# A change to a kernel

A Trainium2 kernel in raw Bass. Each change is traced through the code before it is run; then its result is given, and at the end why.

## The inputs

From the reference program:

~~~python
kernel_name = 'mk_gnn_preln_d4_gnn_r16_04ef42'
~~~

The reference program's inputs, by name, type and shape:

~~~text
x: float32 [3125, 64]
src: int32 [100000]
dst: int32 [100000]
edge_attr_64: float32 [100000, 64]
L0_gnn_Wl: float32 [64, 64]
L0_gnn_Wr: float32 [64, 64]
L0_gnn_att: float32 [1, 4, 16]
L0_gnn_W1: float32 [64, 128]
L0_gnn_b1: float32 [64]
L0_gnn_W2: float32 [64, 64]
L0_gnn_b2: float32 [64]
L1_gnn_W1: float32 [192, 64]
L1_gnn_b1: float32 [64]
L1_gnn_W2: float32 [192, 64]
L1_gnn_b2: float32 [64]
L2_gnn_W: float32 [64, 128]
L2_gnn_b: float32 [64]
L3_gnn_W_att: float32 [64, 512]
L3_gnn_att_src: float32 [8, 64]
L3_gnn_att_dst: float32 [8, 64]
L3_gnn_bias_att: float32 [64]
L3_gnn_W1: float32 [64, 128]
L3_gnn_b1: float32 [128]
L3_gnn_W2: float32 [128, 64]
L3_gnn_b2: float32 [64]
L3_gnn_ln1_g: float32 [64]
L3_gnn_ln1_b: float32 [64]
L3_gnn_ln2_g: float32 [64]
L3_gnn_ln2_b: float32 [64]
~~~

## The kernel

This version passes the check below. Parts that the changes do not touch are left out, as marked.

~~~python
import concourse.bass as bass
from concourse import mybir
from contextlib import ExitStack
import numpy as np
N, D, E = 3125, 64, 100000
P = 128
NC = -(-N // P)
NF = N // P
NR = N - NF * P
NP = NC * P
EP = 125
EC = E // EP
GT = 8
NG = E // (GT * P) + NC
NT = NG * GT
assert NG % 4 == 2 and NG <= P
NG0 = 2 * NG
SG = EC // (2 * GT)
HT = GT // 2
SR = NG // 4
ST = EC // (4 * HT) - SR
MID = (NG - 10) // 4
assert MID >= ST + 2 and (SR + ST) * 4 * HT == EC
REC = D + 2
EPS, SLOPE = 1e-5, 0.2
PM, DENC = 256, 448
# ... lines 27 to 32 stand in the diff
    ctx = ExitStack()
    with ctx:
        def sb(name, shape, dt=F):
            return ctx.enter_context(nc.sbuf_tensor(name, shape, dt))
        def ps(name, shape):
            return ctx.enter_context(nc.psum_tensor(name, shape, F))
        def sem(name):
            return ctx.enter_context(nc.semaphore(name))
        rec = nc.dram_tensor("rec_dram", (P * NT, REC), F).ap()
# ... lines 42 to 48 stand in the diff
        ones = sb("ones", [P, P])
        zrow = sb("zrow", [1, 512])
        onesb = sb("onesb", [P, 1], BF)
        tri = sb("tri", [P, P])
        triinc = sb("triinc", [P, P])
        ident = sb("ident", [P, P])
        identb = sb("identb", [P, P], BF)
# ... lines 56 to 61 stand in the diff
            v = arena[0:EP, k * EC:(k + 1) * EC]
            return v if dt == F else v.bitcast(dt)
        key_i = [cols(0, I), cols(1, I)]
        idf = [cols(2), cols(3)]
        lof = [cols(4), cols(5)]
        bkf = [cols(6), cols(7)]
        slot = [cols(8), cols(9)]
# ... lines 69 to 76 left out
        V3f = V3[:].rearrange("p t h d -> p (t h d)")
        at = [H3 * D]
        def under_V3(parts, *shape):
            size = int(np.prod(shape))
# ... lines 81 to 85 left out
        recst = V3f[0:EP, at[0]:at[0] + 2 * GT * REC].rearrange("p (q t f) -> p q t f", q=2, t=GT)
# ... lines 87 to 95 left out
        vdum = sb("vdum", [1, 4])
        G = sb("G", [P, 4, GT, D + H3])
        oh = sb("oh", [P, 4, GT, P])
        ohb = sb("ohb", [P, 2, GT, P], BF)
        ohT = sb("ohT", [P, 2, GT, P], BF)
# ... lines 101 to 109 left out
        sel3 = sb("sel3", [3 * H3, H3, P], BF)
        mx = sb("mx", [P, 2, H3])
        mn = sb("mn", [P, 2, H3])
        mnr = sb("mnr", [P, H3])
        mnp = sb("mnp", [P, 2, 3 * H3], BF)
        cr = sb("cr", [P, 2, H3])
# ... lines 116 to 121 stand in the diff
        AS = sb("AS", [P, NC, 2 * H3])
        Dn = arena2[:, 0:NC * H3]
        rden, rden0 = (arena2[:, k * NC * H3:(k + 1) * NC * H3].rearrange("p (c h) -> p c h", h=H3) for k in (2, 3))
        b1c0 = sb("b1c0", [D, 1]); b1c3 = sb("b1c3", [2 * D, 1])
# ... lines 126 to 138 left out
        SQ = arena2[:, 3328 + NC * D:3328 + 2 * NC * D].rearrange("p (c d) -> p c d", d=D)
# ... lines 140 to 143 left out
        TB3 = arena[:, 0:NC * (D + H3)].rearrange("p (c d) -> p c d", d=D + H3)
# ... lines 145 to 157 left out
        acc = ps("acc", [P, 4 * 512])
        accw = ps("accw", [P, 512])
        pu = ps("pu", [P, 512])
        pt = ps("pt", [P, 1024])
        ptb = pt[:, 0:512].bitcast(BF)
        psT = pt[:, 512:1024].bitcast(BF)
        names = """iota sel rcp jdone const keys v cnt tot tcol end gm ct ctab rows blank fill attr0 attr1 recst pd scat0 scat1 sst
            sscat0 sscat1 sscat2 sscat3 rob rld0 rld1 rld2 rld3 roh rmm vl slist x wts wtp wtc lnv lns tsrc tp tc lin ev tb up upc xp
# ... lines 166 to 178 stand in the diff
            with eng.Fori(1, n) as i:
                for q in range(2):
                    body(i, q, False)
        class Group:
            def __init__(self, i, t):
                self.g, self.r, self.q, self.turn = i * 4 + t, t % 4, t % 2, i + t // 4
        def after(eng, which, val):
            if not (isinstance(val, int) and val <= 0):
                eng.wait_ge(which, val)
        def quads(eng, n, body, begin=0, end=None):
            if begin == 0:
                for t in range(4):
                    body(Group(0, t))
            turns = n // 4 if end is None else end
            if turns > max(begin, 1):
                with eng.Fori(max(begin, 1), turns) as i:
                    for t in range(4):
                        body(Group(i, t))
            if end is None:
                for t in range(n % 4):
                    body(Group(n // 4, t))
        def pipe(eng, n, step, part=1, between=None, extra=None):
            def at(i, t, all_in=False):
# ... lines 202 to 221 left out
        def _(sp):
            sp.dma_start(key_i[0], t["dst"].rearrange("(p j) -> p j", p=EP)).then_inc(S["keys"], 16)
            sp.dma_start(key_i[1], t["src"].rearrange("(p j) -> p j", p=EP)).then_inc(S["keys"], 16)
# ... lines 225 to 227 left out
            at = 0
            for name, wd in (("L0_gnn_Wl", D), ("L0_gnn_Wr", D), ("L0_gnn_W1", 2 * D), ("L0_gnn_W2", D), ("L2_gnn_W", 2 * D)):
                sp.dma_start(wraw[:, at:at + wd], t[name]).then_inc(S["wts"], 16)
                at += wd
            for k in range(2):
# ... lines 233 to 236 left out
                sp.dma_start(attsd[:, k, :], t["L3_gnn_att_" + ("src", "dst")[k]].rearrange("h c -> (h c)").unsqueeze(0)
                             .to_broadcast([D, H3 * D])).then_inc(S["wts"], 16)
# ... lines 239 to 241 left out
            sp.dma_start(attb[:], t["L0_gnn_att"].rearrange("o h d -> o (h d)").to_broadcast([P, D])).then_inc(S["wts"], 16)
            for k, name in enumerate(("L0_gnn_b2", "L1_gnn_b1", "L1_gnn_b2", "L2_gnn_b", "L3_gnn_b2")):
                sp.dma_start(bias[:, k, :], t[name].unsqueeze(0)).then_inc(S["wts"], 16)
            for k, name in enumerate(("L3_gnn_bias_att", "L3_gnn_ln1_g", "L3_gnn_ln1_b", "L3_gnn_ln2_g", "L3_gnn_ln2_b")):
                sp.dma_start(lnb[:, k, :], t[name].unsqueeze(0).to_broadcast([P, D])).then_inc(S["wts"], 16)
            sp.dma_start(b1c0[:], t["L0_gnn_b1"].unsqueeze(1)).then_inc(S["wts"], 16)
            sp.dma_start(b1c3[:], t["L3_gnn_b1"].unsqueeze(1)).then_inc(S["wts"], 16)
            sp.wait_ge(S["blank"], 4)
            for k in range(2):
# ... lines 251 to 261 stand in the diff
                after(sp, S["rmm"], a.g - 3)
                sp.dma_start(G[:, a.r, :, 0:REC], recv[:, bass.ds(a.g * GT, GT), :]).then_inc(S[f"rld{a.r}"], 16)
            quads(sp, NG, recs)
            def table(k, n, src):
                sp.wait_ge(S["tsrc"], n)
                sp.dma_start(tab[k].rearrange("(c p) d -> p c d", p=P), src).then_inc(S["tb"], 16)
            def stage_gathers(x, n, R0, mid=None):
                def body(a):
                    after(sp, S[f"{x}g{a.r}"], (R0[a.r] + a.turn) * 16 * GT)
                    sp.dma_start(jst[:, a.r, :], jidx[:, bass.ds(a.g * GT, GT)]).then_inc(S[f"{x}j{a.r}"], 16)
                if mid is None:
                    quads(sp, n, body)
                    return
                quads(sp, n, body, 0, mid)
                for r in range(4):
                    sp.wait_ge(S[f"sscat{r}"], (SR + ST) * 16 * HT)
                sp.dma_start(slraw[:], slv).then_inc(S["slist"], 16)
                quads(sp, n, body, mid, mid + 2)
                sp.wait_ge(S["jdone"], 2)
                quads(sp, n, body, mid + 2)
# ... lines 282 to 291 stand in the diff
            sp.dma_start(out[NF * P:N, :], OUTN[0:NR, NF, :]).then_inc(S["out"], 16)
            sp.wait_ge(S["out"], 32)
# ... lines 294 to 299 stand in the diff
            gp.memset(X[:], 0.0).then_inc(S["x"], 1)
            gp.memset(blank[:], 0.0).then_inc(S["blank"], 1)
            gp.memset(slraw[:], 0.0).then_inc(S["blank"], 1)
            gp.wait_ge(S["blank"], 2)
            gp.memset(blank[:, :, D + 1:REC], -1.0).then_inc(S["blank"], 1)
            gp.memset(slraw[:, :, 1:2], -1.0).then_inc(S["blank"], 1)
            gp.wait_ge(S["const"], 2)
            gp.affine_select(out=tri[:], in_=ones[:], compare_op=ALU.is_gt, fill=0.0, base=0,
                             pattern=[[1, P]], channel_multiplier=-1).then_inc(S["const"], 1)
            gp.affine_select(out=triinc[:], in_=ones[:], compare_op=ALU.is_ge, fill=0.0, base=0,
                             pattern=[[1, P]], channel_multiplier=-1).then_inc(S["const"], 1)
            gp.affine_select(out=ident[:], in_=ones[:], compare_op=ALU.is_equal, fill=0.0, base=0,
                             pattern=[[1, P]], channel_multiplier=-1).then_inc(S["const"], 1)
            for n, (sel, H) in enumerate(((sel0, H0), (sel3, H3))):
                gp.memset(sel[:], 0.0).then_inc(S["sel"], 1)
                for k in range(3):
                    gp.wait_ge(S["sel"], 4 * n + k + 1)
                    gp.affine_select(out=sel[:], in_=sel[:], compare_op=ALU.not_equal, fill=1.0, base=-k * H,
                                     pattern=[[-1, H], [0, P]], channel_multiplier=1).then_inc(S["sel"], 1)
            gp.wait_ge(S["fill"], 16 * 3)
            def hold(sem_, val, count):
                gp.wait_ge(S["pd"], count)
                gp.wait_ge(sem_, val)
                nc.gpsimd.tensor_tensor(pdum[:, 1:2], pdum[:, 0:1], pdum[:, 0:1], ALU.add).then_inc(S["pd"], 1)
            def scatter_recs(i, q, first):
                hold(S[f"attr{q}"], (i + 1) * 16, i * 4 + 2 * q + 1)
                hold(S["recst"], (2 * i + q + 1) * 3, i * 4 + 2 * q + 2)
                for k in range(GT):
                    gp.indirect_dma_start(rec[:, :], bass.IndirectOffsetOnAxis(ap=rowst[:, q, k:k + 1], axis=0),
                                          recst[:, q, k, :], None).then_inc(S[f"scat{q}"], 16)
# ... lines 330 to 337 left out
            def gather(x, n, R0, k, wd, freed, scatters=0):
                gp.wait_ge(S["tb"], 16 * (k + 1))
                def rows(a, base, per):
                    at = base + a.g * per
                    hold(S[f"{x}j{a.r}"], (R0[a.r] + a.turn + 1) * 16, at)
                    which, val = freed(a)
                    if isinstance(val, int) and val <= 0:
                        which, val = S[f"{x}j{a.r}"], 16
                    hold(which, val, at + 1)
                    for j in range(GT):
                        gp.indirect_dma_start(G[:, a.r, j, 0:wd], None, tab[k][:, :],
                                              bass.IndirectOffsetOnAxis(ap=jst[:, a.r, j:j + 1], axis=0)).then_inc(S[f"{x}g{a.r}"], 16)
                def rows_and_scatter(a):
                    rows(a, held[0], 3)
                    scatter_s(a.g + 4 * SR, a.r, held[0] + a.g * 3 + 2)
                if scatters:
                    quads(gp, n, rows_and_scatter, 0, scatters)
                    held[0] += 4 * scatters
# ... lines 356 to 364 stand in the diff
            act.wait_ge(S["wtp"], 1)
            A.copy(WT[0:D, :, :], pt[0:D, 0:5 * D].rearrange("p (k d) -> p k d", d=D)).then_inc(S["wtc"], 1)
            for k in (2, 4):
                A.copy(WT[D:2 * D, k, :], pt[D:2 * D, k * D:(k + 1) * D]).then_inc(S["wtc"], 1)
            ntc, nln = [0], [0]
            def transposed(K, dst=None):
                for b in range(-(-NC // 4)):
# ... lines 372 to 374 left out
                    A.copy((T if dst is None else dst)[0:K, b * 512:b * 512 + m], pt[0:K, bank:bank + m]).then_inc(S["tc"], 1)
# ... lines 376 to 380 left out
            def ff_up(n0, func, K, b1):
                for g in range(8):
                    act.wait_ge(S["up"], n0 + g + 1)
                    A.activation(T2[0:K, g * 400:(g + 1) * 400], (pu, accw)[g % 2][0:K, 0:400], func, bias=b1[:]).then_inc(S["upc"], 1)
            sqrt_()
            transposed(D)
            act.wait_ge(S["rows"], 2)
            def stage(i, q, first):
# ... lines 389 to 394 stand in the diff
            pairs(act, SG, stage)
            for q in range(2):
                act.wait_ge(S[f"scat{q}"], SG * 16 * GT)
            def stage_s(s, r, turn):
                c = bass.ds(s * HT, HT)
                after(act, S[f"sscat{r}"], turn * 16 * HT)
                nc.scalar.copy(sst[:, r, :, 0:1], idf[0][:, c].unsqueeze(2)).then_inc(S["sst"], 1)
                nc.scalar.copy(sst[:, r, :, 1:2], lof[1][:, c].unsqueeze(2)).then_inc(S["sst"], 1)
                nc.scalar.copy(rowst[:, r, 0:HT], rowidx[1][:, c]).then_inc(S["sst"], 1)
            def rec_oh(a):
                act.wait_ge(S["roh"], a.g + 1)
                after(act, S["rmm"], a.g - 1)
                nc.scalar.copy(ohb[:, a.q], oh[:, a.r]).then_inc(S["rob"], 1)
# ... lines 408 to 414 left out
            def attention(x, n, H):
# ... lines 416 to 419 left out
                def step(z, a, b, c):
# ... lines 421 to 425 left out
                    if a:
                        act.wait_ge(S[x + "tr"], a.g + 1)
                        after(act, S[x + "pm"], a.g - 1)
                        src = ptb.rearrange("p (t n) -> p t n", n=P)
                        A.copy(ohT[:, a.q], src).then_inc(S[x + "oht"], 1)
                        after(act, S[x + "mx"], (a.g - 1) * H)
                        A.activation(pen[:, a.q], src, ACT.Copy, bias=-BIG, scale=BIG).then_inc(S[x + "pen"], 1)
# ... lines 433 to 437 left out
                    if a:
                        after(act, S[x + "ag"], a.g - 3)
                        A.copy(oh[:, a.r], ohb[:, a.q]).then_inc(S[x + "ohf"], 1)
# ... lines 441 to 482 left out
        def _(v):
            V = nc.vector
            n = [0]
            def link(ins):
                n[0] += 1
                ins.then_inc(S["v"], 1)
                v.wait_ge(S["v"], n[0])
# ... lines 490 to 496 left out
            v.wait_ge(S["keys"], 32)
# ... lines 498 to 504 left out
            base = n[0]
            with v.Fori(0, NC) as b:
                bs = iota[0:EP, bass.ds(b, 1)]
                for l in range(2):
                    V.tensor_scalar(mask[l], bkf[l], bs, 0.0, ALU.is_equal, ALU.add,
                                    accum_out=cnt[l][:, bass.ds(b, 1)]).then_inc(S["cnt"], 1)
# ... lines 511 to 523 left out
            for l in range(2):
                V.tensor_scalar(gmat[:, l, :], iota[0:NC, 0:NG], endc[:, l:l + 1], None, ALU.is_ge).then_inc(S["gm"], 1)
            v.wait_ge(S["ct"], 1)
            V.tensor_scalar(ctab[:, :], acc[0:1, 0:2 * NG], float(NC - 1), None, ALU.min).then_inc(S["ctab"], 1)
            with v.Fori(0, NC) as b:
                bs = iota[0:EP, bass.ds(b, 1)]
                for l in range(2):
                    V.tensor_scalar(mask[l], bkf[l], bs, None, ALU.is_equal).then_inc(S["vl"], 1)
                v.wait_ge(S["vl"], b * 7 + 2)
                for l in range(2):
                    V.tensor_tensor_scan(pos[l], sone, mask[l], off[l][:, bass.ds(b, 1)], ALU.mult, ALU.add).then_inc(S["vl"], 1)
                v.wait_ge(S["vl"], b * 7 + 4)
                V.memset(vdum[:, 0:1], 0.0).then_inc(S["vl"], 1)
                for l in range(2):
                    V.copy_predicated(slot[l], mask[l].bitcast(U), pos[l]).then_inc(S["vl"], 1)
                v.wait_ge(S["vl"], b * 7 + 7)
            for l in range(2):
                link(V.tensor_scalar(key_i[0], slot[l], -1.0, None, ALU.add))
                link(V.tensor_scalar(key_i[1], key_i[0], 7, None, ALU.logical_shift_right))
                link(V.tensor_scalar(key_i[0], key_i[0], 127, None, ALU.bitwise_and))
                link(V.tensor_copy(pos[0], key_i[0]))
# ... lines 545 to 550 stand in the diff
                link(V.tensor_scalar(st[:, 0, :], st[:, 0, :], 1.0 / D, None, ALU.mult))
                link(V.tensor_tensor(XC, src, st[:, 0, :].unsqueeze(2).to_broadcast([P, NC, D]), ALU.subtract))
                link(V.tensor_tensor(SQ, XC, XC, ALU.mult))
                link(V.tensor_reduce(st[:, 1, :], SQ, AX, ALU.add))
                V.tensor_scalar(st[:, 1, :], st[:, 1, :], 1.0 / D, EPS, ALU.mult, ALU.add).then_inc(S["lnv"], 1)
# ... lines 556 to 564 left out
            acc_n = acc[:, 0:NC * D].rearrange("p (c d) -> p c d", d=D)
# ... lines 566 to 578 left out
            V.memset(vdum[:, 0:1], 0.0).then_inc(S["ev"], 1)
            v.wait_ge(S["lin"], 1)
            link(V.tensor_copy(GL, acc_n))
            parts_of(GL, H0, D)
            link(V.memset(A0[:], 0.0))
# ... lines 584 to 589 stand in the diff
                V.tensor_copy(jidx[:, c].unsqueeze(2), G[:, a.r, :, D:D + 1]).then_inc(S["rcp"], 1)
                V.tensor_copy(iloc[:, c].unsqueeze(2), G[:, a.r, :, D + 1:REC]).then_inc(S["rcp"], 1)
                after(v, S["rmm"], a.g - 3)
                V.tensor_tensor(oh[:, a.r], iota1.unsqueeze(1).to_broadcast([P, GT, P]),
                                G[:, a.r, :, D + 1:REC].to_broadcast([P, GT, P]), ALU.is_equal).then_inc(S["roh"], 1)
            quads(v, NG, rec_tiles)
            v.wait_ge(S["rmm"], NG)
# ... lines 597 to 602 left out
            V.tensor_tensor(nbr_r[:], nbr_r[:], deg_b, ALU.mult).then_inc(S["ev"], 1)
            V.memset(vdum[:, 0:1], 0.0).then_inc(S["jdone"], 1)
            def second_list():
# ... lines 606 to 608 left out
                V.memset(vdum[:, 3:4], 0.0).then_inc(S["jdone"], 1)
            def chunk_of(g):
                return nc.values_load(ctab[0:1, bass.ds(g, 1)], engines=[mybir.EngineType.DVE], min_val=0, max_val=NC - 1,
                                      skip_runtime_bounds_check_because="the table is capped at the last chunk")
            def onehots(o, which, a):
                V.tensor_tensor(o, iotab[:].unsqueeze(1).to_broadcast([P, GT, P]),
                                iloc[:, bass.ds(a.g * GT, GT)].unsqueeze(2).to_broadcast([P, GT, P]),
                                ALU.is_equal).then_inc(which, 1)
            def attention(x, n, H):
# ... lines 618 to 621 left out
                def new_maximum(b):
# ... lines 623 to 628 left out
                    V.tensor_tensor(cr[:, b.q, 0:H], m, mn[:, b.q, 0:H], ALU.subtract).then_inc(S[x + "mn"], 1)
# ... lines 630 to 635 left out
                    V.tensor_tensor(mnr[:, 0:H], mn[:, b.q, 0:H], mp[0], ALU.subtract).then_inc(S[x + "mp"], 1)
                    V.tensor_tensor(mp[1], mn[:, b.q, 0:H], mp[0], ALU.subtract).then_inc(S[x + "mp"], 1)
                    v.wait_ge(S[x + "mp"], 4 * b.g + 3)
                    V.tensor_tensor(mp[2], mnr[:, 0:H], mp[1], ALU.subtract).then_inc(S[x + "mp"], 1)
                def step(z, a, b, c):
# ... lines 641 to 648 left out
                    def add_up():
# ... lines 650 to 652 left out
                        at = 2 * c.g
# ... lines 654 to 693 left out
                    if a:
# ... lines 695 to 719 left out
                        V.tensor_copy(p3[0], s3).then_inc(S[x + "sp"], 1)
                        v.wait_ge(S[x + "sp"], 4 * a.g + 1)
                        V.tensor_tensor(r3, s3, p3[0], ALU.subtract).then_inc(S[x + "sp"], 1)
                        V.tensor_tensor(p3[1], s3, p3[0], ALU.subtract).then_inc(S[x + "sp"], 1)
                        v.wait_ge(S[x + "sp"], 4 * a.g + 3)
                        V.tensor_tensor(p3[2], r3, p3[1], ALU.subtract).then_inc(S[x + "sp"], 1)
# ... lines 726 to 732 left out
                    if b:
# ... lines 734 to 738 left out
                        V.tensor_reduce(mne[:, 0:wd].rearrange("p (t h) -> p t h", h=H), pm, AX, ALU.add).then_inc(S[x + "d"], 1)
                        v.wait_ge(S[x + "d"], 3 * b.g + 1)
                        V.tensor_tensor(w_b, sc[:, b.q, 0:wd], mne[:, 0:wd], ALU.subtract).then_inc(S[x + "d"], 1)
# ... lines 742 to 761 left out
            for c in range(NC):
                last = V.tensor_tensor(CAT[:, c, 0:D].rearrange("p (h d) -> p h d", h=H0), A0v[:, c, :, 0:D // H0],
                                       rden0[:, c, 0:H0].unsqueeze(2).to_broadcast([P, H0, D // H0]), ALU.mult)
            last.then_inc(S["v"], 1)
            n[0] += 1
# ... lines 767 to 780 stand in the diff
                    link(V.tensor_tensor(CAT[:, :, D:2 * D], CAT[:, :, D:2 * D], Hn[:], ALU.subtract))
# ... lines 782 to 788 stand in the diff
                else:
                    link(V.tensor_tensor(XC, acc_n, hasin[:].unsqueeze(2).to_broadcast([P, NC, D]), ALU.mult))
# ... lines 791 to 797 stand in the diff
            link(V.tensor_copy(TB3[:, :, 0:D], Hn[:]))
            V.tensor_copy(TB3[:, :, D:D + H3], AS[:, :, 0:H3]).then_inc(S["tsrc"], 1)
            Mv = M[:].rearrange("p (c h) -> p c h", h=H3)
            parts_of(AS[:, :, H3:2 * H3], H3, H3)
# ... lines 802 to 808 stand in the diff
            v.wait_ge(S["init3"], 1)
            attention("d", NG, H3)
            Dv = Dn[:].rearrange("p (c h) -> p c h", h=H3)
            link(V.tensor_scalar(rden[:], Dv, 1e-16, None, ALU.add))
            link(V.reciprocal(rden[:], rden[:]))
            link(V.tensor_scalar(rden[:], rden[:], 1.0 / H3, None, ALU.mult))
            for c in range(NC):
                o = acc3[:, c * H3 * D:(c + 1) * H3 * D].rearrange("p (h d) -> p h d", d=D)
                V.tensor_tensor(o, o, rden[:, c, :].unsqueeze(2).to_broadcast([P, H3, D]), ALU.mult).then_inc(S["fac"], 1)
            v.wait_ge(S["fmm"], NC)
# ... lines 819 to 821 left out
            V.memset(vdum[:, 0:1], 0.0).then_inc(S["ev"], 1)
# ... lines 823 to 825 left out
            V.tensor_tensor(OUTN, X[:], Hn[:], ALU.add).then_inc(S["xp"], 1)
        @block.tensor
        def _(pe):
# ... lines 829 to 835 left out
            for l in range(2):
                o = pu[0:EP, 64 + 32 * l:64 + 32 * l + NC]
                nc.tensor.matmul(o, tri[0:EP, 0:EP], cnt[l][:], start=True, stop=False)
                last = nc.tensor.matmul(o, t128[:, l, :], tri[0:NC, 0:NC], start=False, stop=True)
            last.then_inc(S["end"], 1)
# ... lines 841 to 846 stand in the diff
                last = nc.tensor.transpose(pt[0:wd, k * D:(k + 1) * D], wraw[:, at:at + wd], ident[0:D, 0:D])
                at += wd
            last.then_inc(S["wtp"], 1)
# ... lines 850 to 877 left out
            def zero_acc():
                for k in range(4):
                    nc.tensor.matmul(acc[:, k * 512:(k + 1) * 512], zrow[0:1, 0:P], zrow[0:1, :], start=True, stop=True,
                                     skip_group_check=True)
# ... lines 882 to 886 left out
            transposes(Hn[:], D)
            product([(T, D, WT[0:D, 0, :])], D)
            pe.wait_ge(S["ev"], 2)
            product([(T, D, WT[0:D, 1, :])], D)
            pe.wait_ge(S["tsrc"], 1)
# ... lines 892 to 897 stand in the diff
                pe.wait_ge(S["rob"], a.g + 1)
                pe.wait_ge(S["roh"], a.g + 1)
                o, od = acc[:, bass.ds(chunk * D, D)], accw[:, bass.ds(chunk, 1)]
                for k in range(GT):
                    nc.tensor.matmul(o, oh[:, a.r, k, :], G[:, a.r, k, 0:D], start=False, stop=True, skip_group_check=True)
# ... lines 903 to 905 left out
            def attention(x, n, H, width):
# ... lines 907 to 909 left out
                def step(z, a, b, c):
# ... lines 911 to 916 left out
                    def own_rows():
                        at = chunk_of(a.g) * (3 * width)
# ... lines 919 to 932 left out
                    def gathered(k):
                        if H == H0:
                            left = V0[:, c.q, k].rearrange("p h e -> p (h e)")
                        else:
                            left = V3[:, k].rearrange("p h d -> p (h d)")
                            if k < GT - VA:
                                pe.wait_ge(S[x + "v"], (GT - VA) * c.g + k + 1)
                            else:
                                pe.wait_ge(S[x + "va"], VA * c.g + k - (GT - VA) + 1)
                        m = nc.tensor.matmul(accw[:, 0:H * HD], oh[:, c.r, k, :], left, start=k == 0, stop=k == GT - 1)
                        if k == GT - 1:
                            m.then_inc(S[x + "ag"], 1)
# ... lines 945 to 1000 left out
            hidden(WT[:, 2, :], 2 * D, 0)
            product([(T2, D, WT[0:D, 3, :])], D, 0)
            for r in range(3):
# ... lines 1004 to 1017 stand in the diff
                    transposes(nbr_r[:], D)
                if r < 2:
                    product([(T, 2 * D, W1a[:, r, :]), (NRT, D, W1b[:, r, :])], D, 1 + r)
# ... lines 1021 to 1025 left out
            pe.wait_ge(S["tsrc"], 5)
            pe.wait_ge(S["init3"], 1)
            attention("d", NG, H3, H3)
            for c in range(NC + 1):
                if c < NC:
                    pe.wait_ge(S["fac"], c + 1)
                    if c >= 2:
                        pe.wait_ge(S["ftc"], c - 1)
# ... lines 1034 to 1036 left out
                    last.then_inc(S["ftp"], 1)
                if c:
                    pe.wait_ge(S["ftc"], c)
# ... lines 1040 to 1042 left out
                    last.then_inc(S["fmm"], 1)
# ... lines 1044 to 1066 left out
~~~

## The check

Each version is built for the chip and then run in the instruction-level simulator with its race detector on. The run must end, and the outputs must be finite and agree with the reference within bounds. A version can fail by a data race, a semaphore race, a deadlock, NaN or inf, wrong values, a read of memory that it has not written, or a refusal by the build. The simulator fills memory that was never written with NaN and refuses most reads of bytes that still belong to an earlier tile.

## Change 1, to the kernel above

~~~diff
--- before.py
+++ after.py
@@ -27,6 +27,17 @@
 VA = 5
 BIG = 1e30
 H0, H3 = 4, 8
+LG = 11
+SW = 1 << LG
+KEYOFF = 13 << 20
+KEYINF = (NC << 20) + P
+BT = 16
+NB = 93
+MT = NB * BT
+CJ = NC + 3
+NFIL = NC * CJ
+KP = 80
+assert E // P + NC * NC + 3 * NC <= MT
 def build(nc, t, out):
     F, I, U, BF = mybir.dt.float32, mybir.dt.int32, mybir.dt.uint32, mybir.dt.bfloat16
     ALU, ACT, AX = mybir.AluOpType, mybir.ActivationFunctionType, mybir.AxisListType.X
@@ -42,7 +53,8 @@
         recv = rec.rearrange("(p t) f -> p t f", p=P)
         slist = nc.dram_tensor("slist_dram", (P * NT, 2), F).ap()
         slv = slist.rearrange("(p t) f -> p t f", p=P)
-        tab = [nc.dram_tensor(f"tab{k}_dram", (NP, w), F).ap() for k, w in enumerate((D, D, D, D, D + H3))]
+        tab = [nc.dram_tensor(f"tab{k}_dram", (NP, w), F).ap() for k, w in ((0, D), (1, D + H3))]
+        mt = nc.dram_tensor("mt_dram", (NB, P, BT * P), BF).ap()
         iota = sb("iota", [P, P])
         iota1 = iota[:, :]
         iotab = sb("iotab", [P, P], BF)
@@ -56,6 +68,11 @@
         jidx = sb("jidx", [P, 2 * NT], U)
         iloc = sb("iloc", [P, 2 * NT], BF)
         ctab = sb("ctab", [1, 2 * NG], I)
+        jtab = sb("jtab", [1, MT], I)
+        pidx_i = sb("pidx_i", [P, 8], I)
+        kcol = sb("kcol", [P, 1])
+        sgn = sb("sgn", [P, 8])
+        pads = sb("pads", [NC, 128])
         arena = sb("arena", [P, 13312])
         arena2 = sb("arena2", [P, 6628])
         def cols(k, dt=F):
@@ -116,6 +133,21 @@
         w = sb("w", [P, 2, GT * H3])
         V0 = sb("V0", [P, 2, GT, H0, D // H0 + 1])
         junk = sb("junk", [P, 2, GT * P], BF)
+        ohf_ = oh[:].rearrange("p r t n -> p (r t n)")
+        SB_ = [G[:].rearrange("p r t f -> p (r t f)")[:, 0:SW], ohf_[:, 0:SW]]
+        bkoh = ohf_.bitcast(BF)[0:EP, :].rearrange("p (q f) -> p q f", q=2)[:, :, 0:2 * KP * NC].rearrange("p q (l c b) -> p q l c b", l=2, b=NC)
+        KI = ohf_[:, 0:MT].bitcast(I)
+        KI2 = ohf_[:, SW:SW + MT].bitcast(I)
+        SL = G[:].rearrange("p r t f -> p (r t f)").bitcast(BF)[:, 0:MT]
+        DL = G[:].rearrange("p r t f -> p (r t f)").bitcast(BF)[:, MT:2 * MT]
+        mst = ohf_.bitcast(BF)[:, 2 * SW:4 * SW].rearrange("p (q f) -> p q f", q=2)
+        Dg = junk[0:NC].rearrange("p q f -> p (q f)").bitcast(F)[:, 0:NFIL]
+        kfm_i = arena2[:, 2200:2200 + NFIL].bitcast(I)
+        itab = arena2[0:1, 2112:2112 + MT // 4].bitcast(I)
+        kfm = arena2[:, 2200:2200 + NFIL]
+        mring = ohf_.bitcast(BF).rearrange("p (r t n) -> p r t n", r=4, n=P)
+        hsp = V3f.bitcast(BF)[:, 0:NC * 3 * D]
+        hspv = hsp.rearrange("p (c k d) -> p c k d", k=3, d=D)
         X = sb("X", [P, NC, D])
         Hn = sb("Hn", [P, NC, D])
         M = sb("M", [P, NC * H3])
@@ -166,13 +198,15 @@
             aoh aohf atr aoht apen aown au asp ast asc abc amx amn amp acr apm ad aw av aag aA
             doh dohf dtr doht dpen down du dsp dst dsc dbc dmx dmn dmp dcr dpm dd dw dv dva dag dA
             dden ddn coh cmm init3
-            fac ftp ftc fmm out""".split()
-        names += [f"{x}{k}{r}" for x in "acd" for k in "jg" for r in range(4)]
+            fac ftp ftc fmm out
+            bk bkm pdg pbc srt stp moh mmm mev mo0 mo1 ml0 ml1 ml2 ml3 pix""".split()
+        names += [f"{x}{k}{r}" for x in "ad" for k in "jg" for r in range(4)]
         S = {x: sem("s_" + x) for x in names}
         attr_v = t["edge_attr_64"].rearrange("(p j) d -> p j d", p=EP)
         block = ctx.enter_context(nc.Block())
-        def turns_before(r):
-            return [r * len(range(k, NG, 4)) for k in range(4)]
+        def ring_slot(a, r):
+            slot = (a.r + r * NB) % 4
+            return slot, (len(range(slot, r * NB, 4)) + a.turn + 1) * 16
         def pairs(eng, n, body):
             for q in range(2):
                 body(0, q, True)
@@ -251,11 +285,10 @@
                 sp.dma_start(recv[:, k * NT // 2:(k + 1) * NT // 2, :].rearrange("p (a b) f -> p a (b f)", b=GT),
                              blank[:].rearrange("p b f -> p (b f)").unsqueeze(1).to_broadcast([P, NG // 2, GT * REC])).then_inc(S["fill"], 16)
             sp.dma_start(slv, slraw[:]).then_inc(S["fill"], 16)
-            def attrs(i, q, first):
-                if not first:
-                    sp.wait_ge(S[f"scat{q}"], i * 16 * GT)
-                sp.dma_start(recst[:, q, :, 0:D], attr_v[:, bass.ds((i * 2 + q) * GT, GT), :]).then_inc(S[f"attr{q}"], 16)
-            pairs(sp, SG, attrs)
+            def matrices_out(a):
+                sp.wait_ge(S["mev"], 2 * a.g + 2)
+                sp.dma_start(mt[bass.ds(a.g, 1)].rearrange("o p f -> p (o f)"), mst[:, a.q, :]).then_inc(S[f"mo{a.q}"], 16)
+            quads(sp, NB, matrices_out)
             for q in range(2):
                 sp.wait_ge(S[f"scat{q}"], SG * 16 * GT)
             def recs(a):
@@ -282,10 +315,15 @@
             table(0, 1, GR)
             sp.wait_ge(S["jdone"], 1)
             stage_gathers("a", NG0, (0,) * 4, MID)
+            sp.wait_ge(S["aag"], NG0)
             for r in range(3):
-                table(1 + r, 2 + r, Hn[:])
-                stage_gathers("c", NG, turns_before(r))
-            table(4, 5, TB3)
+                def matrices_in(a):
+                    slot, _ = ring_slot(a, r)
+                    after(sp, S["cmm"], r * NB + a.g - 3)
+                    sp.dma_start(mring[:, slot].rearrange("p t n -> p (t n)"), mt[bass.ds(a.g, 1)].rearrange("o p f -> p (o f)")
+                                 ).then_inc(S[f"ml{slot}"], 16)
+                quads(sp, NB, matrices_in)
+            table(1, 5, TB3)
             stage_gathers("d", NG, (0,) * 4)
             sp.wait_ge(S["xp"], 1)
             sp.dma_start(out[0:NF * P, :].rearrange("(c p) d -> p c d", p=P), OUTN[:, 0:NF, :]).then_inc(S["out"], 16)
@@ -294,6 +332,8 @@
         @block.gpsimd
         def _(gp):
             gp.iota(iota_i[:], [[1, P]], base=0, channel_multiplier=0).then_inc(S["iota"], 1)
+            gp.iota(pidx_i[:, 7:8], [[0, 1]], base=0, channel_multiplier=1).then_inc(S["pix"], 1)
+            gp.iota(kfm_i, [[32, NC], [1, CJ]], base=0, channel_multiplier=0).then_inc(S["pix"], 1)
             gp.memset(ones[:], 1.0).then_inc(S["const"], 1)
             gp.memset(zrow[:], 0.0).then_inc(S["const"], 1)
             gp.memset(pdum[:], 0.0).then_inc(S["pd"], 1)
@@ -356,9 +396,7 @@
                 quads(gp, n, lambda a: rows(a, held[0], 2), scatters)
                 held[0] += 2 * n
             gather("a", NG0, (0,) * 4, 0, D, lambda a: (S["av"], a.g - 3), ST)
-            for r in range(3):
-                gather("c", NG, turns_before(r), 1 + r, D, lambda a: (S["cmm"], r * NG + a.g - 3))
-            gather("d", NG, (0,) * 4, 4, D + H3, lambda a: (S["dag"], a.g - 3))
+            gather("d", NG, (0,) * 4, 1, D + H3, lambda a: (S["dag"], a.g - 3))
         @block.scalar
         def _(act):
             A = nc.scalar
@@ -389,6 +427,7 @@
                 c = bass.ds((i * 2 + q) * GT, GT)
                 if not first:
                     act.wait_ge(S[f"scat{q}"], i * 16 * GT)
+                nc.scalar.dma_start(recst[:, q, :, 0:D], attr_v[:, c, :]).then_inc(S[f"attr{q}"], 16)
                 nc.scalar.copy(recst[:, q, :, D:D + 1], idf[1][:, c].unsqueeze(2)).then_inc(S["recst"], 1)
                 nc.scalar.copy(recst[:, q, :, D + 1:D + 2], lof[0][:, c].unsqueeze(2)).then_inc(S["recst"], 1)
                 nc.scalar.copy(rowst[:, q, :], rowidx[0][:, c]).then_inc(S["recst"], 1)
@@ -545,6 +584,46 @@
                 link(V.tensor_copy(pos[1], key_i[1]))
                 link(V.scalar_tensor_tensor(slot[l], pos[0], float(NT), pos[1], ALU.mult, ALU.add))
                 V.tensor_copy(rowidx[l][:], slot[l]).then_inc(S["rows"], 1)
+            def bucket_ones(i, q, first):
+                c = bass.ds((i * 2 + q) * KP, KP)
+                if not first:
+                    v.wait_ge(S["bkm"], i * 2 + q - 1)
+                for l in range(2):
+                    V.tensor_tensor(bkoh[:, q, l], iota[0:EP, 0:NC].unsqueeze(1).to_broadcast([EP, KP, NC]),
+                                    bkf[l][:, c].unsqueeze(2).to_broadcast([EP, KP, NC]), ALU.is_equal).then_inc(S["bk"], 1)
+            pairs(v, EC // (2 * KP), bucket_ones)
+            link(V.memset(SB_[0], float(KEYINF - KEYOFF)))
+            keys = SB_[0][0:EP, 0:EC]
+            link(V.scalar_tensor_tensor(keys, bkf[0], 32.0, bkf[1], ALU.mult, ALU.add))
+            link(V.scalar_tensor_tensor(keys, keys, 128.0, lof[0], ALU.mult, ALU.add))
+            link(V.tensor_scalar(keys, keys, 256.0, float(-KEYOFF), ALU.mult, ALU.add))
+            link(V.tensor_tensor(keys, keys, lof[1], ALU.add))
+            v.wait_ge(S["pix"], 2)
+            link(V.tensor_copy(kcol[:], pidx_i[:, 7:8]))
+            for q in range(7):
+                link(V.tensor_scalar(pidx_i[:, q:q + 1], pidx_i[:, 7:8], q, 1, ALU.logical_shift_right, ALU.bitwise_and))
+            link(V.tensor_copy(sgn[:, 0:7], pidx_i[:, 0:7]))
+            link(V.tensor_scalar(sgn[:, 0:7], sgn[:, 0:7], -2.0, 1.0, ALU.mult, ALU.add))
+            link(V.tensor_scalar(kfm, kfm_i, float(1 << 15), float(-(NC << 20)), ALU.mult, ALU.add))
+            v.wait_ge(S["bkm"], EC // KP)
+            count = pu[0:NC, 160:160 + NC]
+            tiles, ti, need = pads[:, 0:NC], pads[:, 32:32 + NC], pads[:, 64:64 + CJ]
+            row, row_i = pads[:, 96:100], pads[:, 100:104].bitcast(I)
+            link(V.tensor_scalar(ti, count, float(P - 1), None, ALU.add))
+            link(V.tensor_copy(tiles.bitcast(I), ti))
+            link(V.tensor_scalar(tiles.bitcast(I), tiles.bitcast(I), 7, None, ALU.logical_shift_right))
+            link(V.tensor_copy(ti, tiles.bitcast(I)))
+            link(V.scalar_tensor_tensor(need[:, 0:NC], ti, float(P), count, ALU.mult, ALU.subtract))
+            link(V.tensor_reduce(row[:, 0:1], ti, AX, ALU.add))
+            link(V.tensor_scalar(row[:, 1:2], row[:, 0:1], 3.0, None, ALU.add))
+            link(V.tensor_copy(row_i[:, 0:1], row[:, 1:2]))
+            link(V.tensor_scalar(row_i[:, 0:1], row_i[:, 0:1], 2, None, ALU.logical_shift_right))
+            link(V.tensor_copy(row[:, 1:2], row_i[:, 0:1]))
+            link(V.scalar_tensor_tensor(row[:, 2:3], row[:, 1:2], 4.0, row[:, 0:1], ALU.mult, ALU.subtract))
+            for m in range(3):
+                link(V.tensor_scalar(need[:, NC + m:NC + m + 1], row[:, 2:3], float(m), float(P), ALU.is_gt, ALU.mult))
+            V.tensor_tensor(Dg.rearrange("p (i j) -> p i j", j=CJ), ident[0:NC, 0:NC].unsqueeze(2).to_broadcast([NC, NC, CJ]),
+                            need.unsqueeze(1).to_broadcast([NC, NC, CJ]), ALU.mult).then_inc(S["pdg"], 1)
             nln = [0]
             def norm(dst, src, g=None, b=None):
                 link(V.tensor_reduce(st[:, 0, :], src, AX, ALU.add))
@@ -584,6 +663,92 @@
             V.memset(vdum[:, 0:1], 0.0).then_inc(S["ev"], 1)
             v.wait_ge(S["lin"], 2)
             V.tensor_copy(GR, acc_n).then_inc(S["tsrc"], 1)
+            v.wait_ge(S["pbc"], 1)
+            for h in range(2):
+                fill = SB_[0][:, EC + h * NFIL // 2:EC + (h + 1) * NFIL // 2]
+                link(V.scalar_tensor_tensor(fill, pt[:, h * 512:h * 512 + NFIL // 2], kcol[:, 0:1], kfm[:, h * NFIL // 2:(h + 1) * NFIL // 2],
+                                            ALU.is_gt, ALU.mult))
+                link(V.tensor_scalar(fill, fill, float(KEYINF - KEYOFF), None, ALU.add))
+            at, turned = [0], [0]
+            def compare(dist, size):
+                src, dst = SB_[at[0]], SB_[1 - at[0]]
+                def halves(buf, lo, step):
+                    if size is None:
+                        return buf.rearrange("p (g k d) -> p g k d", k=2, d=dist)[:, :, lo, :]
+                    both = buf.rearrange("p (o r g k d) -> p o r g k d", r=2, g=size // (2 * dist), k=2, d=dist)
+                    return [both[:, :, r, :, lo if r == 0 or not step else 1 - lo, :] for r in range(2)]
+                if size is None:
+                    V.tensor_tensor(halves(dst, 0, 0), halves(src, 0, 0), halves(src, 1, 0), ALU.min).then_inc(S["v"], 1)
+                    V.tensor_tensor(halves(dst, 1, 0), halves(src, 0, 0), halves(src, 1, 0), ALU.max).then_inc(S["v"], 1)
+                    n[0] += 2
+                else:
+                    for op, k in ((ALU.min, 0), (ALU.max, 1)):
+                        o, a, b = halves(dst, k, 1), halves(src, 0, 0), halves(src, 1, 0)
+                        for r in range(2):
+                            V.tensor_tensor(o[r], a[r], b[r], op).then_inc(S["v"], 1)
+                            n[0] += 1
+                at[0] = 1 - at[0]
+                v.wait_ge(S["v"], n[0])
+            def signed(k):
+                buf = SB_[at[0]]
+                link(V.tensor_scalar(buf, buf, sgn[:, k - LG:k - LG + 1], None, ALU.mult))
+            def turn_over(k=None):
+                V.memset(vdum[:, 0:1], 0.0).then_inc(S["srt"], 1)
+                dst = SB_[1 - at[0]]
+                for q in range(4):
+                    v.wait_ge(S["stp"], 4 * turned[0] + q + 1)
+                    o, i = dst[:, q * 512:(q + 1) * 512], acc[:, q * 512:(q + 1) * 512]
+                    if k is None:
+                        V.tensor_copy(o, i).then_inc(S["v"], 1)
+                    else:
+                        V.tensor_scalar(o, i, sgn[:, k - LG:k - LG + 1], None, ALU.mult).then_inc(S["v"], 1)
+                    n[0] += 1
+                v.wait_ge(S["v"], n[0])
+                turned[0] += 1
+                at[0] = 1 - at[0]
+            for k in range(1, LG + 8):
+                if k == LG:
+                    signed(k)
+                if k > LG:
+                    turn_over()
+                    for q in reversed(range(k - LG)):
+                        compare(1 << q, 1 << (k - LG) if k < LG + 7 else None)
+                    turn_over(k if k < LG + 7 else None)
+                for q in reversed(range(min(k, LG))):
+                    compare(1 << q, 1 << k if k < LG else None)
+                if LG <= k < LG + 7:
+                    signed(k)
+            V.memset(vdum[:, 0:1], 0.0).then_inc(S["srt"], 1)
+            v.wait_ge(S["stp"], 4 * turned[0] + 4)
+            link(V.tensor_copy(KI.rearrange("p (g b) -> p b g", b=BT), acc[:, :].rearrange("p (b g) -> p b g", g=P)[:, :, 0:NB]))
+            link(V.tensor_scalar(KI2, KI, 255, None, ALU.bitwise_and))
+            link(V.tensor_copy(SL, KI2))
+            link(V.tensor_scalar(KI2, KI, 8, 127, ALU.logical_shift_right, ALU.bitwise_and))
+            link(V.tensor_copy(DL, KI2))
+            link(V.tensor_scalar(jtab[:], KI[0:1, :], 15, 31, ALU.logical_shift_right, ALU.bitwise_and))
+            link(V.tensor_scalar(jtab[:], jtab[:], NC - 1, None, ALU.min))
+            link(V.tensor_scalar(itab, KI[0:1, :].rearrange("o (g k) -> o g k", k=4)[:, :, 0], float(KEYOFF), None, ALU.add))
+            link(V.tensor_scalar(itab, itab, 20, None, ALU.logical_shift_right))
+            link(V.tensor_scalar(itab, itab, NC - 1, None, ALU.min))
+            def matrix_ones(u, q):
+                after(v, S["mmm"], u - 1)
+                for o, lo in ((ohT, SL), (ohb, DL)):
+                    V.tensor_tensor(o[:, q], iotab[:].unsqueeze(1).to_broadcast([P, GT, P]),
+                                    lo[:, bass.ds(u * GT, GT)].unsqueeze(2).to_broadcast([P, GT, P]), ALU.is_equal).then_inc(S["moh"], 1)
+            def matrix_kept(u, q, slot, uses):
+                v.wait_ge(S["mmm"], u + 1)
+                after(v, S[f"mo{slot}"], uses * 16)
+                V.tensor_copy(mst[:, slot, q * GT * P:(q + 1) * GT * P], acc[:, q * GT * P:(q + 1) * GT * P]).then_inc(S["mev"], 1)
+            def matrices(a):
+                matrix_ones(a.g * 2, 0)
+                if not (isinstance(a.g, int) and a.g == 0):
+                    matrix_kept(a.g * 2 - 1, 1, 1 - a.q, (a.turn - a.r // 4) * 2 + a.r // 2 - 1 if a.q else a.turn * 2 + a.r // 2 - 1)
+                matrix_ones(a.g * 2 + 1, 1)
+                matrix_kept(a.g * 2, 0, a.q, a.turn * 2 + a.r // 2)
+            quads(v, NB, matrices)
+            matrix_kept(2 * NB - 1, 1, (NB - 1) % 2, (NB - 1) // 2)
+            for q in range(2):
+                v.wait_ge(S[f"mo{q}"], 16 * len(range(q, NB, 2)))
             def rec_tiles(a):
                 v.wait_ge(S[f"rld{a.r}"], (a.turn + 1) * 16)
                 c = bass.ds(a.g * GT, GT)
@@ -767,14 +932,15 @@
             V.tensor_copy(CAT[:, :, D:2 * D], Hn[:]).then_inc(S["ev"], 1)
             v.wait_ge(S["lin"], 3)
             link(V.tensor_tensor(X[:], X[:], acc_n, ALU.add))
+            def split_rows():
+                link(V.tensor_copy(hspv[:, :, 0, :], Hn[:]))
+                link(V.tensor_tensor(SQ, Hn[:], hspv[:, :, 0, :], ALU.subtract))
+                link(V.tensor_copy(hspv[:, :, 1, :], SQ))
+                V.tensor_tensor(hspv[:, :, 2, :], SQ, hspv[:, :, 1, :], ALU.subtract).then_inc(S["tsrc"], 1)
             norm(Hn[:], X[:])
-            V.memset(vdum[:, 0:1], 0.0).then_inc(S["tsrc"], 1)
+            split_rows()
             for r in range(3):
-                def gathered(a):
-                    after(v, S["cmm"], r * NG + a.g - 3)
-                    onehots(oh[:, a.r], S["coh"], a)
-                quads(v, NG, gathered)
-                v.wait_ge(S["cmm"], (r + 1) * NG)
+                v.wait_ge(S["cmm"], (r + 1) * NB)
                 link(V.tensor_copy(CAT[:, :, 0:D], Hn[:]))
                 link(V.tensor_tensor(CAT[:, :, D:2 * D], acc_n, deg_b, ALU.mult))
                 if r == 2:
@@ -782,7 +948,8 @@
                 V.memset(vdum[:, 0:1], 0.0).then_inc(S["ev"], 1)
                 v.wait_ge(S["lin"], 4 + r)
                 if r == 0:
-                    V.tensor_scalar(Hn[:], acc_n, 0.0, None, ALU.max).then_inc(S["tsrc"], 1)
+                    link(V.tensor_scalar(Hn[:], acc_n, 0.0, None, ALU.max))
+                    split_rows()
                     continue
                 if r == 1:
                     link(V.tensor_scalar(XC, acc_n, 0.0, None, ALU.max))
@@ -791,7 +958,7 @@
                 link(V.tensor_tensor(X[:], X[:], XC, ALU.add))
                 norm(Hn[:], X[:])
                 if r == 1:
-                    V.memset(vdum[:, 0:1], 0.0).then_inc(S["tsrc"], 1)
+                    split_rows()
             V.memset(vdum[:, 0:1], 0.0).then_inc(S["ev"], 1)
             v.wait_ge(S["lin"], 7)
             link(V.tensor_copy(AS[:], acc[:, 0:NC * 2 * H3].rearrange("p (c h) -> p c h", h=2 * H3)))
@@ -802,7 +969,7 @@
             link(V.tensor_tensor(Mv, AS[:, :, 0:H3], AS[:, :, H3:2 * H3], ALU.add))
             link(V.scalar_tensor_tensor(Mv, Mv, SLOPE, Mv, ALU.mult, ALU.max))
             link(V.memset(Dn[:], 1.0))
-            v.wait_ge(S["tb"], 16 * 5)
+            v.wait_ge(S["tb"], 16 * 2)
             for h in range(H3):
                 last = V.tensor_copy(acc3.rearrange("p (c h d) -> p c h d", h=H3, d=D)[:, :, h, :], Hn[:])
             last.then_inc(S["init3"], 1)
@@ -841,6 +1008,13 @@
             pe.wait_ge(S["gm"], 2)
             last = nc.tensor.matmul(acc[0:1, 0:2 * NG], ones[0:NC, 0:1], gmat[:, :, :].rearrange("p l t -> p (l t)"), start=True, stop=True)
             last.then_inc(S["ct"], 1)
+            def bucket_count(i, q, first):
+                pe.wait_ge(S["bk"], 4 * i + 2 * q + 2)
+                for k in range(KP):
+                    last = nc.tensor.matmul(pu[0:NC, 160:160 + NC], bkoh[:, q, 0, k, :], bkoh[:, q, 1, k, :],
+                                            start=first and q == 0 and k == 0, stop=True, skip_group_check=True)
+                last.then_inc(S["bkm"], 1)
+            pairs(pe, EC // (2 * KP), bucket_count)
             pe.wait_ge(S["wts"], 16 * 31)
             at = 0
             for k, wd in enumerate((D, D, 2 * D, D, 2 * D)):
@@ -892,6 +1066,33 @@
             def chunk_of(g):
                 return nc.values_load(ctab[0:1, bass.ds(g, 1)], engines=[mybir.EngineType.PE], min_val=0, max_val=NC - 1,
                                       skip_runtime_bounds_check_because="the table is capped at the last chunk")
+            pe.wait_ge(S["pdg"], 1)
+            for h in range(2):
+                last = nc.tensor.matmul(pt[:, h * 512:h * 512 + NFIL // 2], ones[0:NC, :], Dg[:, h * NFIL // 2:(h + 1) * NFIL // 2],
+                                        start=True, stop=True)
+            last.then_inc(S["pbc"], 1)
+            at = 0
+            for k in range(15):
+                pe.wait_ge(S["srt"], k + 1)
+                if k % 2 == 0:
+                    at = (at + (LG * (LG + 1) // 2 if k == 0 else 1 + LG)) % 2
+                else:
+                    at = (at + 1 + (k + 1) // 2) % 2
+                for b in range(16):
+                    last = nc.tensor.transpose(acc[:, b * P:(b + 1) * P], SB_[at][:, b * P:(b + 1) * P], ident[:])
+                    if b % 4 == 3:
+                        last.then_inc(S["stp"], 1)
+            def matrix_mm(a):
+                for q in range(2):
+                    u = a.g * 2 + q
+                    pe.wait_ge(S["moh"], u * 2 + 2)
+                    after(pe, S["mev"], u - 1)
+                    for k in range(GT):
+                        last = nc.tensor.matmul(acc[:, (q * GT + k) * P:(q * GT + k + 1) * P], ohT[:, q, k, :], ohb[:, q, k, :],
+                                                start=True, stop=True)
+                    last.then_inc(S["mmm"], 1)
+            quads(pe, NB, matrix_mm)
+            pe.wait_ge(S["mev"], 2 * NB)
             zero_acc()
             def rec_mm(a):
                 chunk = chunk_of(a.g)
@@ -1004,14 +1205,20 @@
                 pe.wait_ge(S["tsrc"], 2 + r)
                 zero_acc()
                 def mean_mm(a):
-                    chunk = chunk_of(a.g)
-                    pe.wait_ge(S["coh"], r * NG + a.g + 1)
-                    pe.wait_ge(S[f"cg{a.r}"], (turns_before(r)[a.r] + a.turn + 1) * 16 * GT)
-                    o = acc[:, bass.ds(chunk * D, D)]
-                    for k in range(GT):
-                        last = nc.tensor.matmul(o, oh[:, a.r, k, :], G[:, a.r, k, 0:D], start=False, stop=True, skip_group_check=True)
+                    slot, landed = ring_slot(a, r)
+                    pe.wait_ge(S[f"ml{slot}"], landed)
+                    for g in range(BT // 4):
+                        chunk = nc.values_load(itab[0:1, bass.ds(a.g * (BT // 4) + g, 1)], engines=[mybir.EngineType.PE], min_val=0, max_val=NC - 1,
+                                               skip_runtime_bounds_check_because="the table is capped at the last chunk")
+                        o = acc[:, bass.ds(chunk * D, D)]
+                        for k in range(4):
+                            rows = nc.values_load(jtab[0:1, bass.ds(a.g * BT + g * 4 + k, 1)], engines=[mybir.EngineType.PE], min_val=0,
+                                                  max_val=NC - 1, skip_runtime_bounds_check_because="the table is capped at the last chunk")
+                            for m in range(3):
+                                last = nc.tensor.matmul(o, mring[:, slot, g * 4 + k, :], hsp[:, bass.ds(rows * (3 * D) + m * D, D)],
+                                                        start=False, stop=True, skip_group_check=True)
                     last.then_inc(S["cmm"], 1)
-                quads(pe, NG, mean_mm)
+                quads(pe, NB, mean_mm)
                 pe.wait_ge(S["ev"], 5 + r)
                 transposes(CAT, 2 * D)
                 if r == 0:
~~~

### Trace

1. Hunks in diff order.
   - Constants: LG=11, SW=2048, KEYOFF, KEYINF, BT=16, NB=93, MT=1488, CJ=28, NFIL=700, KP=80.
   - DRAM: `tab` shrinks to two tables; `mt` is new.
   - SBUF: `jtab`, `pidx_i`, `kcol`, `sgn`, `pads` are new. Views lie over `G`, `oh`, `junk`, `arena2` and `V3`.
   - Semaphores: 16 added, the eight c ones dropped, `ring_slot` added.
   - SP: `attrs` becomes `matrices_out`; c tables become `matrices_in`; table d becomes 1.
   - gpsimd: two iotas added, c gathers removed.
   - ACT: issues the attribute DMA.
   - Vector: bucket one-hots, keys, padding counts, bitonic sort, matrices, `split_rows`; the wait becomes `tb` 32.
   - Tensor: bucket counts into `pu`, broadcast into `pt`, 15 turns, matrix products in `acc`, new `mean_mm`.

2. Sizes. NC=25, NG=97+25=122, EC=800. The new assert reads 781+625+75=1481 <= 1488. `G` holds 4*8*72=2304 floats, at least 2048; `SL` and `DL` need 2976 of 4608 bf16. `oh` holds 4096 floats: `SB_[1]` is 0:2048, `KI` 0:1488, `KI2` 2048:3536, `mst` 2048:4096, and `mring` is 4*16*128=8192 bf16, all of it. `Dg` needs 700 of 1024 floats. `hsp` needs 4800 of the 8192 bf16 of `V3`. All fit.

3. Bucket counts. `pairs` has 5 turns. At i=1, q=0 Vector waits `bkm` >= 1, the product that read slot 0; at i=4, q=1 it waits 8, of unit 7. Tensor waits `bk` 4i+2q+2, both halves. `start` is true only at the first of 800 matmuls, so the [25,25] counts at `pu` 160:185 accumulate. The start clears bits and not data elsewhere in the bank, as the Trainium skill's PSUM page states. The readers wait `bkm` 10.

4. Do the keys stay exact in fp32? (24*32+24)*128+127, times 256, is about 26 million but a multiple of 256, so it is exact; minus 13<<20 gives a magnitude below 2^24, then the source row is added. The memset gives partitions 125 to 127 the infinite key. Closed.

5. Padding. `need` is ceil(count/128)*128-count, and columns 25..27 are 128 where the tile count lacks a multiple of four. The fill compares the broadcast need with `kcol`; a filler key is ((i*32+j)<<15)+128 in offset form, from the iota (32i+j) in columns i*28+j, which matches `Dg`. Its source field 128 matches no iota value, hence a zero row. Columns 800:1500 of `G` receive it. `pt` is rewritten after Tensor has waited `tsrc` 1 and `pdg`; the products before it consumed the transposed rows. The exact `tc` wait is left out.

6. Bitonic sort. For k=1..10 the view (o r g k d) reverses direction in the r=1 blocks. At k=11 `sgn` of partition bit 0 alternates the rows. At k=12 the turned layout has low free bits equal to the row; dist 1 and size 2 alternate on row bit 1, and the turn back multiplies by `sgn[:,1]`, the same bit. At k=18 there is no sign and the size is `None`: ascending. `signed(k)` undoes the sign for 11..17. Consistent.

7. Does Tensor read the buffer Vector left? Before the first turn 66 comparisons: parity 0; Tensor adds 66. After it come one flip and one comparison: Tensor adds 1+1. Then a flip and eleven: 12. At k=3 it is 1+2. At k=14 it is 12. Turns: 7*2+1=15, matching `range(15)`. `stp` rises four per turn, once per bank, and Vector copies bank q after 4*turned+q+1. Vector writes only the other buffer until all four have arrived, and Tensor rewrites `acc` only after the next `srt`, which follows the wait on `v`. No race, no bank collision.

8. Decoding. The last transpose puts element p*2048+b*128+c at partition c, column b*128+p; `KI` column g*16+b is tile 16g+b. KEYOFF is a multiple of 2^20, so the low 20 bits survive two's complement. `itab` adds KEYOFF in fp32, where the sum passes 2^24 and may lose one unit. Can that carry into bit 20? The j field is at most 27 of 31, so no. The cap sends 25 to 24. Every fourth tile gives the destination chunk because totals are multiples of four.

9. Matrices. Tensor unit u waits `moh` 2u+2 and `mev` u-1; Vector unit u waits `mmm` u-1. Halves of `acc` are two banks each. `matrix_kept` for block g waits g//2 stores of its slot. In the q=1 branch the second half of block g-1 waits g//2-1, one fewer. Is that a hole? The first half of that same block already waited (g-1)//2 = g//2 on the same queue, so the weaker wait adds no hazard. Last: block 92, slot 0, 46 uses. Vector then waits 47 and 46 stores before `oh` is reused. `recs` overwrites `G` only after SP waited `mev` 186, past every read of `SL` and `DL`.

10. Deadlock by the moved DMAs? SP now blocks on `mev` before `recs`; Vector needs `lin` 2 and the sort, which need Tensor and the earlier ACT copies, not records. ACT issues attribute DMAs after `scat` waits and gpsimd holds `attr`. No cycle. Attribute slot reuse waits i*16*GT as before.

11. Ring. Round 1, g=0: slot 93%4=1, earlier uses len(range(1,93,4))=23, landed 24*16. SP waits `cmm` 93-3=90, that is block 89, the last user of slot 1. Right. In round 0 SP waits `aag` 244, the end of reads of `oh`; `mt` was stored before that through `mo`. One semaphore per slot satisfies the DMA page's warning on shared semaphores.

12. `mean_mm`: lhsT is [source, destination], the right side rows at 192*j+64*m, three bf16 parts of Hn. `zero_acc` sets the bits first, so start=False adds. `split_rows` rewrites `hsp` only after `cmm` (r+1)*93. `tsrc` runs 1, 2, 3, 4, 5; the table d wait of 5 and the two `tb` waits of 32 agree.

13. Placement. `itab` at `arena2` 2112:2484 must live through three rounds, and `kfm` at 2200:2900 from the start until `pbc`. The lines placing `CAT`, `T`, `GR` and others are left out, so no overlap is shown. `itab` overwrites `kfm` after its last read. The new tensors add about 6.5 KB per partition; the total cannot be formed. `mean_mm` adds many register loads per unrolled body; the Trainium skill does not say how registers are bounded.

14. Weighing. No printed line breaks order, counts or values. The riskiest new access is the ring load over `oh`, closed by `sp.wait_ge(S["aag"], NG0)` and the `cmm` wait. What remains is unseen placement, space or registers. The forecast is a pass.

Verdict before the run: it passes the check (chance of passing: 71 in 100).

### Result

The version passed the check. It also gave the right result on a Trainium2 chip.

## Why change 1 passed

A near version failed with a data race:

~~~text
RaceCondition: Single-core race (core 0)
WRITE(oh) without proper synchronization with prior op WRITE(oh) that updates s_ml0 to 384, but this WRITE only waited on s_ml0 >= 368. Both are SDMA packets (numbered per (queue, engine) ring, over the whole run, in the order their producers registered them): prior is packets on HWDGE queue of SP (qSPDynamicHW) engines 0,1,2,3,4,5,6,7,8,9,10,11,12,13,14,15 (#589 on engine 0); current is packets on HWDGE queue of SP (qSPDynamicHW) engines 0,1,2,3,4,5,6,7,8,9,10,11,12,13,14,15 (#590 on engine 0): same ring (engine 0), but no packet from #589 up to (not including) #590 carries DMB or WB, and a b [cut]
[cut]
~~~

From that version to this one (the hunks that bear on the fault; 2 others are left out):

~~~diff
--- before.py
+++ after.py
@@ -205,6 +205,7 @@
         attr_v = t["edge_attr_64"].rearrange("(p j) d -> p j d", p=EP)
         block = ctx.enter_context(nc.Block())
-        def turns_before(r):
-            return [r * len(range(k, NB, 4)) for k in range(4)]
+        def ring_slot(a, r):
+            slot = (a.r + r * NB) % 4
+            return slot, (len(range(slot, r * NB, 4)) + a.turn + 1) * 16
         def pairs(eng, n, body):
             for q in range(2):
@@ -318,7 +319,8 @@
             for r in range(3):
                 def matrices_in(a):
+                    slot, _ = ring_slot(a, r)
                     after(sp, S["cmm"], r * NB + a.g - 3)
-                    sp.dma_start(mring[:, a.r].rearrange("p t n -> p (t n)"), mt[bass.ds(a.g, 1)].rearrange("o p f -> p (o f)")
-                                 ).then_inc(S[f"ml{a.r}"], 16)
+                    sp.dma_start(mring[:, slot].rearrange("p t n -> p (t n)"), mt[bass.ds(a.g, 1)].rearrange("o p f -> p (o f)")
+                                 ).then_inc(S[f"ml{slot}"], 16)
                 quads(sp, NB, matrices_in)
             table(1, 5, TB3)
@@ -1204,5 +1206,6 @@
                 zero_acc()
                 def mean_mm(a):
-                    pe.wait_ge(S[f"ml{a.r}"], (turns_before(r)[a.r] + a.turn + 1) * 16)
+                    slot, landed = ring_slot(a, r)
+                    pe.wait_ge(S[f"ml{slot}"], landed)
                     for g in range(BT // 4):
                         chunk = nc.values_load(itab[0:1, bass.ds(a.g * (BT // 4) + g, 1)], engines=[mybir.EngineType.PE], min_val=0, max_val=NC - 1,
@@ -1213,5 +1216,5 @@
                                                   max_val=NC - 1, skip_runtime_bounds_check_because="the table is capped at the last chunk")
                             for m in range(3):
-                                last = nc.tensor.matmul(o, mring[:, a.r, g * 4 + k, :], hsp[:, bass.ds(rows * (3 * D) + m * D, D)],
+                                last = nc.tensor.matmul(o, mring[:, slot, g * 4 + k, :], hsp[:, bass.ds(rows * (3 * D) + m * D, D)],
                                                         start=False, stop=True, skip_group_check=True)
                     last.then_inc(S["cmm"], 1)
~~~

The easiest place to break is the ring `mring`, four slots over `oh`, where one round hands over to the next. NB is 93, not a multiple of four.

In the near version the slot was `a.r`, restarting at 0 each round. Blocks 0, 4, ..., 92 of round 0 use slot 0, which is 24 loads, so `s_ml0` ends at 384. Round 1, block 0 loads slot 0 again after `after(sp, S["cmm"], r * NB + a.g - 3)`, a wait for 90. That covers blocks 0 to 89, not block 92. The newest slot 0 load known to be finished is block 88's, whose value is 23*16 = 368. The message gives exactly this pair: a write that "only waited on s_ml0 >= 368" against one that "updates s_ml0 to 384".

The passing version computes `slot = (a.r + r * NB) % 4`. Round 1 starts in slot 1, last used by block 89, which `cmm` 90 covers. Round 2 starts in slot 2 (186 % 4) and waits for 183, covering global block 182. The landed count follows: (23+0+1)*16 = 384 on `ml1` for round 1, block 0.

The rule, that a lag of three frees a slot only if slots follow the global block number, comes from the code. The DMA page adds that the writes of two loads on one queue are not ordered by that queue, and the message agrees.

The trace in hindsight. The forecast was right. Step 11 decided it: it took the round boundary, found slot 93 % 4 = 1, 23 earlier uses and `cmm` 90 reaching block 89, which is precisely where the near version raced. The recounts agree: 66 comparisons before the first turn, 15 turns and 60 counts of `stp`, 47 and 46 stores, 6,532 bytes of new tensors. Step 9 was also right that one wait is a count short and that the earlier wait on the same queue covers it. Steps 5 and 13 rested partly on left-out lines, and step 13 left placement, space and registers open; the pass settles build and simulator, and the separate chip run gave the right result.

To carry over. When a ring of slots runs through several rounds and reuse is guarded by a running count with a fixed lag, check the first block of each later round. If the round length is not a multiple of the ring size and nothing but that lag guards the hand-over, slot and landed count must follow the global block number.
